# Causal linear cross-attention by Toeplitz matmuls, then a gated quantised feed-forward layer

A Trainium2 kernel in raw Bass, and a series of changes to it. Each change is traced through the code, then its result is given.

The kernel handles 16 heads in four blocks of four, and software-pipelines the attention of block `i` with the feed-forward layer of block `i - 1`: a prologue, a loop over `i` = 1 and 2, and an unrolled tail. Per block, key products made mostly on gpsimd pass through Toeplitz matmuls into two `conv` buffers, are multiplied by normalised, transposed queries on the vector engine, and are summed by transposes into the PSUM bank `turn`. The attention result is added to `x_sb`, normalised again, split into two fp16 parts and sent through gate and up matmuls in six chunks; `hidden` is split into `h_hi` and `h_lo` before the down matmuls, whose scaled result is added to `x_sb` and stored. All ordering between engines is by counting semaphores, where `wait` compares against `block * per_block + offset`. The five semaphores in `credited` start at one, so waits on them ask for one more than the real number of increments.

## The inputs

The reference program's inputs, by name, type and shape:

~~~text
x: float32 [8, 128, 256]
ctx_2048: float32 [8, 128, 256]
L0_xattn_ssm_kernel: float32 [16, 256]
L0_xattn_D: float32 [16]
L0_ffn_wq_gate: int32 [704, 256]
L0_ffn_s_gate: float32 [704]
L0_ffn_wq_up: int32 [704, 256]
L0_ffn_s_up: float32 [704]
L0_ffn_wq_down: int32 [256, 704]
L0_ffn_s_down: float32 [256]
~~~

## The kernel

This version passes the check below.

~~~python
from contextlib import ExitStack
import concourse.bass as bass
from concourse import mybir
F32 = mybir.dt.float32
F32R = mybir.dt.float32r
F16 = mybir.dt.float16
I32 = mybir.dt.int32
ALU = mybir.AluOpType
ACT = mybir.ActivationFunctionType
P = 128
B, H, C, L = 8, 16, 8, 256
HID = 704
ZERO_POINT = 128.0
EPS = 1e-5
HALVES = L // P
EXT = C + C // 2
PAIRS = C * (C // 2) + C // 2
COLS = B * PAIRS
TILE_HEADS = P // (B * C)
BLOCK_HEADS = 2 * TILE_HEADS
TILES = H // TILE_HEADS
BLOCKS = H // BLOCK_HEADS
ROWS = 2 * P
CHUNKS = -(-HID // P)
WARM_UP = 20
CHANNEL = B * TILE_HEADS
SPARE = 3 * CHANNEL
BACK = 4 * P + SPARE
CROSS = BACK + 3 * (P + SPARE)
TERMS = CROSS + P
SLOT_AT = [0, P, 2 * P, 3 * P, BACK, BACK + P + SPARE, BACK + 2 * (P + SPARE), CROSS]
def view(ap, offset, dims):
    return bass.AP(ap.tensor, ap.offset + offset, [list(ap.ap[0])] + [list(d) for d in dims])
def chunk_size(t):
    return min(P, HID - t * P)
def build(nc, x, ctx_ext, taps, skip, wg_t, s_gate, wu_t, s_up, wd_t, s_down, taps_pad, out):
    with ExitStack() as ctx:
        def sb(name, shape, dt=F32):
            return ctx.enter_context(nc.sbuf_tensor(name, shape, dt))
        def sem(name):
            return ctx.enter_context(nc.semaphore(name))
        x_sb = sb("x_sb", [P, TILES, L])
        k_ext = sb("k_ext", [P, H, HALVES, EXT * B])
        products = sb("products", [P, H, HALVES * COLS])
        windows = sb("windows", [P, BLOCK_HEADS, L])
        toeplitz = sb("toeplitz", [P, BLOCK_HEADS, L])
        taps_sb = sb("taps_sb", [H, P + L])
        skip_all = sb("skip_all", [P, H])
        anti = sb("anti", [P, P])
        skip_sb = sb("skip_sb", [H, 1])
        ident = sb("ident", [P, P])
        zeros = sb("zeros", [P, 2 * P], F16)
        q_rows = sb("q_rows", [P, 2, L])
        q_ext = sb("q_ext", [P, 2, TILE_HEADS * HALVES * EXT * B])
        terms = sb("terms", [P, 2, HALVES * TERMS])
        ident16 = sb("ident16", [P, P], F16)
        f_rows = sb("f_rows", [P, 2, L])
        f_row_parts = sb("f_row_parts", [P, 2, 2, L], F16)
        f_parts = sb("f_parts", [P, 2, HALVES, ROWS], F16)
        stats_q = sb("stats_q", [P, TILES, 6])
        moments_q = sb("moments_q", [P, TILES, 2])
        variance_q = sb("variance_q", [P, TILES])
        rstd_q = sb("rstd_q", [P, TILES])
        stats_f = sb("stats_f", [P, 2, 6])
        moments_f = sb("moments_f", [P, 2, 2])
        variance_f = sb("variance_f", [P, 2])
        rstd_f = sb("rstd_f", [P, 2])
        minus_half = sb("minus_half", [P, TILES])
        wg_int = sb("wg_int", [P, HALVES, HID], I32)
        wu_int = sb("wu_int", [P, HALVES, HID], I32)
        wd_int = sb("wd_int", [P, CHUNKS, L], I32)
        wg = sb("wg", [P, HALVES, HID], F16)
        wu = sb("wu", [P, HALVES, HID], F16)
        wd = sb("wd", [P, CHUNKS, L], F32R)
        sg_sb = sb("sg_sb", [P, CHUNKS])
        su_sb = sb("su_sb", [P, CHUNKS])
        sd_sb = sb("sd_sb", [P, L])
        gate_act = sb("gate_act", [P, CHUNKS, ROWS])
        hidden = sb("hidden", [P, CHUNKS, ROWS])
        h_hi = sb("h_hi", [P, CHUNKS, ROWS], F32R)
        h_lo = sb("h_lo", [P, CHUNKS, ROWS], F32R)
        ffn_out = sb("ffn_out", [P, 2, L])
        BANK = 512
        conv = [ctx.enter_context(nc.psum_tensor(f"conv{n}", [P, 2 * BANK], F32)) for n in range(2)]
        HALF0 = BANK - COLS
        turn = ctx.enter_context(nc.psum_tensor("turn", [P, BANK], F32))
        turn16 = turn[:, :].bitcast(F16).rearrange("p (n c l) -> p n c l", n=4, c=HALVES)[:, 0:2]
        gate_up = [ctx.enter_context(nc.psum_tensor(f"gate_up{n}", [P, 2, ROWS], F32)) for n in range(2)]
        down = ctx.enter_context(nc.psum_tensor("down", [P, 2, L], F32))
        taps_loaded = sem("taps_loaded")
        taps_ready = sem("taps_ready")
        taps_stored = sem("taps_stored")
        windows_loaded = [sem("window0_loaded"), sem("windows_loaded")]
        skip_loaded = sem("skip_loaded")
        windows_ready = sem("windows_ready")
        toeplitz_loaded = [sem(f"toeplitz_loaded{s}") for s in range(BLOCK_HEADS)]
        x0_loaded, x_loaded = sem("x0_loaded"), sem("x_loaded")
        k_loaded = [sem("k_head0_loaded"), sem("k_block0_loaded"), sem("k_block1_loaded"), sem("k_loaded")]
        w_loaded = [sem("wg_loaded"), sem("wu_loaded"), sem("wd_loaded")]
        w_ready = sem("w_ready")
        zeros_ready = sem("zeros_ready")
        ident_zeroed, ident_ready, anti_ready = sem("ident_zeroed"), sem("ident_ready"), sem("anti_ready")
        first_made = sem("first_made")
        made = sem("made")
        conv_done = sem("conv_done")
        half_ready = sem("half_ready")
        q_stats = sem("q_stats")
        q_moments = sem("q_moments")
        q_variance = sem("q_variance")
        q_rstd = sem("q_rstd")
        q_normed = sem("q_normed")
        q_turned = sem("q_turned")
        q_ready = sem("q_ready")
        terms_ready = sem("terms_ready")
        summed = sem("summed")
        x1_steps = sem("x1_steps")
        f_rstd = sem("f_rstd")
        f_steps = sem("f_steps")
        f_normed = sem("f_normed")
        f_turned = sem("f_turned")
        f_ready = sem("f_ready")
        gate_up_done = sem("gate_up_done")
        gate_act_ready = sem("gate_act_ready")
        hidden_ready = sem("hidden_ready")
        h_hi_ready = sem("h_hi_ready")
        h_lo_ready = sem("h_lo_ready")
        chunk_down = sem("chunk_down")
        waited = sem("waited")
        out_scaled = sem("out_scaled")
        out_ready = sem("out_ready")
        out_stored = sem("out_stored")
        credited = (chunk_down, hidden_ready, h_lo_ready, out_ready, out_scaled)
        def wait(eng, semaphore, per_block, block, offset):
            credit = 1 if semaphore in credited else 0
            if not isinstance(block, int) or per_block * block + offset > 0:
                eng.wait_ge(semaphore, block * per_block + (offset + credit))
        def wait_place(eng, semaphore, per_block, block, offset):
            wait(eng, semaphore, per_block, block, offset if isinstance(block, int) else max(offset, 0))
        def multiply_pairs(eng, n, done):
            k = k_ext[:, bass.ds(n, 1)]
            o = products[:, bass.ds(n, 1)]
            eng.tensor_tensor(
                view(o, 0, [[COLS, HALVES], [C * B, 4], [1, C * B]]),
                view(k, 0, [[EXT * B, HALVES], [0, 4], [1, C * B]]),
                view(k, 0, [[EXT * B, HALVES], [B, 4], [1, C * B]]), ALU.mult)
            eng.tensor_tensor(
                view(o, 4 * C * B, [[COLS, HALVES], [1, 4 * B]]),
                view(k, 0, [[EXT * B, HALVES], [1, 4 * B]]),
                view(k, 4 * B, [[EXT * B, HALVES], [1, 4 * B]]), ALU.mult).then_inc(done, 1)
        def subtract_high(eng, i, t):
            m = chunk_size(t)
            wait(eng, h_hi_ready, CHUNKS, i, t + 1)
            wait_place(eng, chunk_down, CHUNKS, i, t + 1 - CHUNKS)
            eng.tensor_tensor(h_lo[0:m, t, :], hidden[0:m, t, :], h_hi[0:m, t, :],
                              ALU.subtract).then_inc(h_lo_ready, 1)
        def add_ffn(eng, i, r):
            x1 = x_sb[:, bass.ds(i * 2 + r, 1), :]
            wait(eng, out_scaled, 2, i, r + 1)
            eng.tensor_tensor(x1, x1, ffn_out[:, r:r + 1, :], ALU.add).then_inc(out_ready, 1)
        def gate_up_of(i, t):
            if isinstance(i, int) and i == BLOCKS - 1 and t >= 2:
                n, half = divmod(t - 2, 2)
                return conv[n][:, half * BANK:(half + 1) * BANK].rearrange("p (n l) -> p n l", n=2)
            return gate_up[t % 2][:, :, :]
        block = ctx.enter_context(nc.Block())
        @block.sync
        def _(sp):
            def load_toeplitz(i, s):
                src = bass.AP(taps_pad.tensor, (i * BLOCK_HEADS + s) * (P + L) + 1, [[1, P], [1, L]])
                sp.dma_start(toeplitz[:, s, :], src).then_inc(toeplitz_loaded[s], 16)
            def store(i, r):
                wait(sp, out_ready, 2, i, r + 1)
                sp.dma_start(out_at(i, r), x_at(i, r)).then_inc(out_stored, 16)
            def out_at(i, r):
                return out[bass.ds((i * 2 + r) * P, P), :]
            def x_at(i, r):
                return x_sb[:, bass.ds(i * 2 + r, 1), :]
            sp.dma_start(k_ext[:, 0:1], ctx_ext[:, 0:1]).then_inc(k_loaded[0], 16)
            sp.dma_start(skip_all[:, :], skip.rearrange("h a -> (h a)").partition_broadcast(P)).then_inc(skip_loaded, 16)
            sp.dma_start(k_ext[:, 1:BLOCK_HEADS], ctx_ext[:, 1:BLOCK_HEADS]).then_inc(k_loaded[1], 16)
            sp.dma_start(windows[:, 1:, :],
                         bass.AP(taps.tensor, P + L + 1, [[1, P], [P + L, BLOCK_HEADS - 1], [1, L]]))\
                .then_inc(windows_loaded[1], 16)
            sp.dma_start(taps_sb[:, :], taps).then_inc(taps_loaded, 16)
            sp.dma_start(skip_sb[:, :], skip).then_inc(taps_loaded, 16)
            heads = slice(BLOCK_HEADS, 2 * BLOCK_HEADS)
            sp.dma_start(k_ext[:, heads], ctx_ext[:, heads]).then_inc(k_loaded[2], 16)
            sp.dma_start(x_sb[:, 2:TILES, :], x[ROWS:, :].rearrange("(t p) l -> p t l", p=P)).then_inc(x_loaded, 16)
            sp.wait_ge(taps_ready, 1)
            sp.dma_start(taps_pad, taps_sb[:, :]).then_inc(taps_stored, 16)
            sp.wait_ge(taps_stored, 16)
            for s in range(BLOCK_HEADS):
                load_toeplitz(1, s)
            sp.dma_start(wg_int[:, :, :], wg_t.rearrange("(c p) n -> p c n", p=P)).then_inc(w_loaded[0], 16)
            sp.dma_start(wu_int[:, :, :], wu_t.rearrange("(c p) n -> p c n", p=P)).then_inc(w_loaded[1], 16)
            heads = slice(2 * BLOCK_HEADS, H)
            sp.dma_start(k_ext[:, heads], ctx_ext[:, heads]).then_inc(k_loaded[3], 16)
            full = (CHUNKS - 1) * P
            sp.dma_start(wd_int[:, 0:CHUNKS - 1, :],
                         wd_t[0:full, :].rearrange("(t p) n -> p t n", p=P)).then_inc(w_loaded[2], 16)
            sp.dma_start(wd_int[0:HID - full, CHUNKS - 1, :], wd_t[full:HID, :]).then_inc(w_loaded[2], 16)
            sp.dma_start(sg_sb[:, :], s_gate).then_inc(w_loaded[2], 16)
            sp.dma_start(su_sb[:, :], s_up).then_inc(w_loaded[2], 16)
            sp.dma_start(sd_sb[:, :], s_down.partition_broadcast(P)).then_inc(w_loaded[2], 16)
            def reload(i):
                for s in range(BLOCK_HEADS):
                    wait(sp, conv_done, BLOCK_HEADS, i, s + 1)
                    load_toeplitz(i + 1, s)
            with sp.Fori(1, BLOCKS - 1) as i:
                reload(i)
                store(i - 1, 0)
                store(i - 1, 1)
            for i in range(BLOCKS - 2, BLOCKS):
                store(i, 0)
                store(i, 1)
            sp.wait_ge(out_stored, 16 * TILES)
        @block.gpsimd
        def _(pool):
            for semaphore in credited:
                pool.sem_inc(semaphore, 1)
            nc.gpsimd.memset(minus_half[:, :], -0.5).then_inc(half_ready, 1)
            nc.gpsimd.memset(ident[:, :], 0.0).then_inc(ident_zeroed, 1)
            nc.gpsimd.memset(anti[:, :], 0.0).then_inc(ident_zeroed, 1)
            pool.wait_ge(half_ready, 1)
            pool.wait_ge(ident_zeroed, 2)
            nc.gpsimd.affine_select(out=anti[:, :], in_=anti[:, :], compare_op=ALU.not_equal, fill=1.0,
                                    base=1 - P, pattern=[[1, P]], channel_multiplier=1).then_inc(anti_ready, 1)
            nc.gpsimd.affine_select(out=ident[:, :], in_=ident[:, :], compare_op=ALU.not_equal, fill=1.0,
                                    base=0, pattern=[[-1, P]], channel_multiplier=1).then_inc(ident_ready, 1)
            pool.wait_ge(ident_ready, 1)
            nc.gpsimd.tensor_copy(ident16[:, :], ident[:, :]).then_inc(ident_ready, 1)
            def root(base, power, result, done):
                nc.gpsimd.tensor_tensor(result, base, power, ALU.pow).then_inc(done, 1)
            def root_q(tiles, count):
                pool.wait_ge(q_variance, count)
                root(variance_q[:, tiles], minus_half[:, tiles], rstd_q[:, tiles], q_rstd)
            def root_f(i, r):
                wait(pool, x1_steps, 8, i, 4 * r + 4)
                wait(pool, f_normed, 2, i, r - 1)
                root(variance_f[:, r:r + 1], minus_half[:, 0:1], rstd_f[:, r:r + 1], f_rstd)
            def low_hidden(i, t):
                subtract_high(nc.gpsimd, i, t)
            def make(n):
                multiply_pairs(nc.gpsimd, n, made)
            def step(i):
                n = BLOCK_HEADS * i + BLOCK_HEADS
                low_hidden(i - 1, 0)
                make(n)
                low_hidden(i - 1, 1)
                make(n + 1)
                low_hidden(i - 1, 2)
                root_f(i, 0)
                low_hidden(i - 1, 3)
                make(n + 2)
                root_f(i, 1)
                low_hidden(i - 1, 4)
                make(n + 3)
                low_hidden(i - 1, 5)
                add_ffn(nc.gpsimd, i - 1, 0)
                add_ffn(nc.gpsimd, i - 1, 1)
            def last_step(i):
                low_hidden(i - 1, 0)
                root_f(i, 0)
                low_hidden(i - 1, 1)
                root_f(i, 1)
                for t in range(2, CHUNKS):
                    low_hidden(i - 1, t)
                add_ffn(nc.gpsimd, i - 1, 0)
                add_ffn(nc.gpsimd, i - 1, 1)
            root_q(slice(0, 2), 1)
            pool.wait_ge(k_loaded[1], 16)
            make(2)
            make(3)
            pool.wait_ge(k_loaded[2], 16)
            make(4)
            make(5)
            root_q(slice(2, TILES), 2)
            root_f(0, 0)
            make(6)
            root_f(0, 1)
            make(7)
            pool.wait_ge(k_loaded[3], 16)
            with pool.Fori(1, BLOCKS - 1) as i:
                step(i)
            last_step(BLOCKS - 1)
        @block.scalar
        def _(act):
            def evict_q(i, r):
                wait(act, q_turned, 2, i, r + 1)
                wait(act, terms_ready, BLOCK_HEADS, i, 2 * r + 2 - BLOCK_HEADS)
                o, src = q_ext[:, r, :], turn[:, :]
                half, head = EXT * B, HALVES * EXT * B
                nc.scalar.activation(
                    view(o, 0, [[head, TILE_HEADS], [half, HALVES], [1, C * B]]),
                    view(src, 0, [[1, TILE_HEADS], [P, HALVES], [TILE_HEADS, C * B]]), ACT.Copy)
                nc.scalar.activation(
                    view(o, C * B, [[head, TILE_HEADS], [half, HALVES], [1, 4 * B]]),
                    view(src, 0, [[1, TILE_HEADS], [P, HALVES], [TILE_HEADS, 4 * B]]),
                    ACT.Copy).then_inc(q_ready, 1)
            def evict_f(i, r):
                wait(act, f_turned, 2, i, r + 1)
                nc.scalar.activation(f_parts[:, :, :, r * P:(r + 1) * P], turn16, ACT.Copy).then_inc(f_ready, 1)
            def gate(i, t):
                m = chunk_size(t)
                wait(act, gate_up_done, CHUNKS, i, t + 1)
                wait_place(act, hidden_ready, CHUNKS, i, t + 1 - CHUNKS)
                nc.scalar.activation(gate_act[0:m, t, :], gate_up_of(i, t)[0:m, 0, :], ACT.Silu,
                                     scale=sg_sb[0:m, t:t + 1]).then_inc(gate_act_ready, 1)
            def hidden_high(i, t):
                m = chunk_size(t)
                wait(act, hidden_ready, CHUNKS, i, t + 1)
                wait_place(act, chunk_down, CHUNKS, i, t + 1 - CHUNKS)
                nc.scalar.activation(h_hi[0:m, t, :], hidden[0:m, t, :], ACT.Copy).then_inc(h_hi_ready, 1)
            def convert(weights, integers):
                return nc.scalar.activation(weights, integers, ACT.Copy, bias=-ZERO_POINT)
            def convert_gate_up():
                act.wait_ge(w_loaded[0], 16)
                convert(wg[:, :, :], wg_int[:, :, :])
                act.wait_ge(w_loaded[1], 16)
                convert(wu[:, :, :], wu_int[:, :, :]).then_inc(w_ready, 1)
            def convert_down():
                act.wait_ge(w_loaded[2], 5 * 16)
                convert(wd[:, 0:CHUNKS - 1, :], wd_int[:, 0:CHUNKS - 1, :])
                m = chunk_size(CHUNKS - 1)
                convert(wd[0:m, CHUNKS - 1, :], wd_int[0:m, CHUNKS - 1, :]).then_inc(w_ready, 1)
            def step(i, current, following):
                if current and not following:
                    evict_q(i, 1)
                gate(i - 1, 0)
                if following:
                    evict_q(i, 1)
                gate(i - 1, 1)
                hidden_high(i - 1, 0)
                gate(i - 1, 2)
                hidden_high(i - 1, 1)
                gate(i - 1, 3)
                hidden_high(i - 1, 2)
                gate(i - 1, 4)
                hidden_high(i - 1, 3)
                gate(i - 1, 5)
                if current:
                    evict_f(i, 0)
                hidden_high(i - 1, 4)
                if current:
                    evict_f(i, 1)
                if following:
                    evict_q(i + 1, 0)
                hidden_high(i - 1, 5)
            act.dma_start(windows[:, 0, :], bass.AP(taps.tensor, 1, [[1, P], [1, L]])).then_inc(windows_loaded[0], 16)
            act.dma_start(x_sb[:, 0:2, :], x[0:ROWS, :].rearrange("(t p) l -> p t l", p=P)).then_inc(x0_loaded, 16)
            nc.scalar.preload_act_table(ACT.Silu)
            evict_q(0, 0)
            evict_q(0, 1)
            convert_gate_up()
            evict_f(0, 0)
            evict_f(0, 1)
            evict_q(1, 0)
            convert_down()
            with act.Fori(1, BLOCKS - 1) as i:
                step(i, True, True)
            step(BLOCKS - 1, True, False)
            step(BLOCKS, False, False)
        @block.vector
        def _(dve):
            dve.memset(zeros[:, :], 0.0).then_inc(zeros_ready, 1)
            def first_window(s):
                dve.scalar_tensor_tensor(out=windows[:, s, 0:P], in0=anti[:, :], scalar=skip_all[:, s:s + 1],
                                         in1=windows[:, s, 0:P], op0=ALU.mult, op1=ALU.add).then_inc(windows_ready, 1)
            def tile_of(i, r):
                return x_sb[:, bass.ds(i * 2 + r, 1), :].rearrange("p t l -> p (t l)")
            def variances_q(tiles, count):
                for t in tiles:
                    last = dve.bn_stats(stats_q[:, t, :], x_sb[:, t, :])
                last.then_inc(q_stats, 1)
                dve.wait_ge(q_stats, count)
                for t in tiles:
                    last = dve.bn_aggr(moments_q[:, t, :], stats_q[:, t, :])
                last.then_inc(q_moments, 1)
                dve.wait_ge(q_moments, count)
                dve.tensor_scalar(variance_q[:, tiles[0]:tiles[-1] + 1],
                                  view(moments_q[:, tiles[0], :], 1, [[2, len(tiles)]]), EPS, None,
                                  ALU.add).then_inc(q_variance, 1)
            def norm_q(i, r):
                tile = bass.ds(i * 2 + r, 1)
                wait(dve, q_turned, 2, i, r - 1)
                dve.tensor_scalar(q_rows[:, r, :], tile_of(i, r),
                                  moments_q[:, tile, 0:1].rearrange("p t c -> p (t c)"), rstd_q[:, tile],
                                  ALU.subtract, ALU.mult).then_inc(q_normed, 1)
            def wait_apart(semaphore, per_block, i, offset):
                wait(dve, semaphore, per_block, i, offset)
                dve.sem_inc(waited, 1)
            def add_attention(i, r):
                x1 = tile_of(i, r)
                wait(dve, summed, 2, i, r + 1)
                dve.tensor_tensor(x1, x1, turn[:, 0:L], ALU.add).then_inc(x1_steps, 1)
                wait_apart(x1_steps, 8, i, 4 * r + 1)
                dve.bn_stats(stats_f[:, r, :], x1).then_inc(x1_steps, 1)
                wait_apart(x1_steps, 8, i, 4 * r + 2)
                dve.bn_aggr(moments_f[:, r, :], stats_f[:, r, :]).then_inc(x1_steps, 1)
                wait(dve, x1_steps, 8, i, 4 * r + 3)
                dve.tensor_scalar(variance_f[:, r:r + 1], moments_f[:, r, 1:2], EPS, None,
                                  ALU.add).then_inc(x1_steps, 1)
            def norm_f(i, r):
                wait(dve, f_rstd, 2, i, r + 1)
                dve.tensor_scalar(f_rows[:, r, :], tile_of(i, r), moments_f[:, r, 0:1], rstd_f[:, r:r + 1],
                                  ALU.subtract, ALU.mult).then_inc(f_steps, 1)
                wait(dve, f_steps, 4, i, 2 * r + 1)
                wait(dve, f_turned, 2, i, r - 1)
                dve.tensor_copy(f_row_parts[:, r, 0, :], f_rows[:, r, :]).then_inc(f_steps, 1)
                wait(dve, f_steps, 4, i, 2 * r + 2)
                dve.tensor_tensor(f_row_parts[:, r, 1, :], f_rows[:, r, :], f_row_parts[:, r, 0, :],
                                  ALU.subtract).then_inc(f_normed, 1)
            def multiply_terms(i, s):
                r, h = s // TILE_HEADS, s % TILE_HEADS
                wait(dve, conv_done, BLOCK_HEADS, i, s + 1)
                if h == 0:
                    wait(dve, q_ready, 2, i, r + 1)
                    wait(dve, summed, 2, i, r - 1)
                y = conv[s % 2][:, :]
                q = q_ext[:, r, :]
                z = terms[:, r, :]
                half = EXT * B
                q0 = h * HALVES * half
                to = TILE_HEADS
                dve.tensor_tensor(view(z, h, [[TERMS, HALVES], [P, 4], [to, C * B]]),
                                  view(y, HALF0, [[COLS, HALVES], [C * B, 4], [1, C * B]]),
                                  view(q, q0, [[half, HALVES], [B, 4], [1, C * B]]), ALU.mult)
                dve.tensor_tensor(view(z, h + BACK + CHANNEL,
                                       [[TERMS, HALVES], [P + SPARE + CHANNEL, 3], [to, C * B]]),
                                  view(y, HALF0 + C * B, [[COLS, HALVES], [C * B, 3], [1, C * B]]),
                                  view(q, q0, [[half, HALVES], [0, 3], [1, C * B]]), ALU.mult)
                dve.tensor_tensor(view(z, h + BACK - 2 * CHANNEL,
                                       [[TERMS, HALVES], [P + SPARE + CHANNEL, 3], [to, 3 * B]]),
                                  view(y, HALF0 + (C + 5) * B, [[COLS, HALVES], [C * B, 3], [1, 3 * B]]),
                                  view(q, q0 + 5 * B, [[half, HALVES], [0, 3], [1, 3 * B]]), ALU.mult)
                dve.tensor_tensor(view(z, h + CROSS, [[TERMS, HALVES], [4 * CHANNEL, 2], [to, 4 * B]]),
                                  view(y, HALF0 + 4 * C * B, [[COLS, HALVES], [0, 2], [1, 4 * B]]),
                                  view(q, q0 + 4 * B, [[half, HALVES], [4 * B, 2], [1, 4 * B]]),
                                  ALU.mult).then_inc(terms_ready, 1)
            def hidden_units(i, t):
                m = chunk_size(t)
                wait(dve, gate_act_ready, CHUNKS, i, t + 1)
                wait_place(dve, h_lo_ready, CHUNKS, i, t + 1 - CHUNKS)
                dve.scalar_tensor_tensor(out=hidden[0:m, t, :], in0=gate_up_of(i, t)[0:m, 1, :],
                                         scalar=su_sb[0:m, t:t + 1], in1=gate_act[0:m, t, :],
                                         op0=ALU.mult, op1=ALU.mult).then_inc(hidden_ready, 1)
            def scale_out(i):
                wait(dve, chunk_down, CHUNKS, i, CHUNKS)
                for r in range(2):
                    wait_place(dve, out_ready, 2, i, r - 1)
                    dve.tensor_tensor(ffn_out[:, r, :], down[:, r, :], sd_sb[:, :],
                                      ALU.mult).then_inc(out_scaled, 1)
            def first_step():
                multiply_terms(0, 2)
                dve.wait_ge(x_loaded, 16)
                variances_q(range(2, TILES), 2)
                add_attention(0, 0)
                multiply_terms(0, 3)
                dve.wait_ge(q_rstd, 2)
                norm_q(1, 0)
                norm_f(0, 0)
                add_attention(0, 1)
                norm_q(1, 1)
                norm_f(0, 1)
                multiply_terms(1, 0)
                multiply_terms(1, 1)
            def step(i):
                hidden_units(i - 1, 0)
                multiply_terms(i, 2)
                hidden_units(i - 1, 1)
                multiply_terms(i, 3)
                hidden_units(i - 1, 2)
                add_attention(i, 0)
                hidden_units(i - 1, 3)
                norm_q(i + 1, 0)
                norm_f(i, 0)
                add_attention(i, 1)
                hidden_units(i - 1, 4)
                norm_q(i + 1, 1)
                norm_f(i, 1)
                hidden_units(i - 1, 5)
                multiply_terms(i + 1, 0)
                multiply_terms(i + 1, 1)
                scale_out(i - 1)
            def last_step(i):
                multiply_terms(i, 2)
                hidden_units(i - 1, 0)
                multiply_terms(i, 3)
                add_attention(i, 0)
                hidden_units(i - 1, 1)
                norm_f(i, 0)
                add_attention(i, 1)
                hidden_units(i - 1, 2)
                norm_f(i, 1)
                for t in range(3, CHUNKS):
                    hidden_units(i - 1, t)
                scale_out(i - 1)
            def last_ffn(i):
                hidden_units(i, 0)
                for t in range(1, CHUNKS):
                    hidden_units(i, t)
                    subtract_high(dve, i, t - 1)
                subtract_high(dve, i, CHUNKS - 1)
                scale_out(i)
                for r in range(2):
                    add_ffn(dve, i, r)
            dve.wait_ge(k_loaded[0], 16)
            multiply_pairs(dve, 0, first_made)
            dve.wait_ge(windows_loaded[0], 16)
            dve.wait_ge(skip_loaded, 16)
            dve.wait_ge(anti_ready, 1)
            first_window(0)
            dve.wait_ge(x0_loaded, 16)
            variances_q(range(0, 2), 1)
            dve.wait_ge(k_loaded[1], 16)
            multiply_pairs(dve, 1, first_made)
            dve.wait_ge(windows_loaded[1], 16)
            first_window(1)
            dve.wait_ge(q_rstd, 1)
            norm_q(0, 0)
            norm_q(0, 1)
            first_window(2)
            first_window(3)
            dve.wait_ge(taps_loaded, 32)
            dve.tensor_tensor(taps_sb[:, P:P + 1], taps_sb[:, P:P + 1], skip_sb[:, :], ALU.add).then_inc(taps_ready, 1)
            multiply_terms(0, 0)
            multiply_terms(0, 1)
            first_step()
            with dve.Fori(1, BLOCKS - 1) as i:
                step(i)
            last_step(BLOCKS - 1)
            last_ffn(BLOCKS - 1)
        @block.tensor
        def _(pe):
            def turn_q(i, r):
                wait(pe, q_normed, 2, i, r + 1)
                if r == 0:
                    wait(pe, f_ready, 2, i, 0)
                else:
                    wait(pe, q_ready, 2, i, 1)
                for c in range(HALVES):
                    last = nc.tensor.transpose(turn[:, c * P:(c + 1) * P], q_rows[:, r, c * P:(c + 1) * P],
                                               ident[:, :])
                last.then_inc(q_turned, 1)
            def turn_f(i, r):
                wait(pe, f_normed, 2, i, r + 1)
                if r == 0:
                    wait(pe, x1_steps, 8, i, 5)
                else:
                    wait(pe, f_ready, 2, i, 1)
                for part in range(2):
                    for c in range(HALVES):
                        last = nc.tensor.transpose(turn16[:, part, c, :],
                                                   f_row_parts[:, r, part, c * P:(c + 1) * P], ident16[:, :])
                last.then_inc(f_turned, 1)
            def convolve(i, s):
                if isinstance(i, int) and i == 0:
                    if s < 2:
                        pe.wait_ge(first_made, s + 1)
                    else:
                        pe.wait_ge(made, s - 1)
                    pe.wait_ge(windows_ready, s + 1)
                else:
                    wait(pe, made, BLOCK_HEADS, i, s - 1)
                    wait(pe, toeplitz_loaded[s], 16, i, 0)
                wait(pe, terms_ready, BLOCK_HEADS, i, s - 1)
                y = conv[s % 2]
                halves = [products[:, bass.ds(i * BLOCK_HEADS + s, 1), c * COLS:(c + 1) * COLS]
                          .rearrange("p h n -> p (h n)") for c in range(HALVES)]
                matrix = windows if isinstance(i, int) and i == 0 else toeplitz
                within, across = matrix[:, s, 0:P], matrix[:, s, P:L]
                nc.tensor.matmul(y[:, HALF0:BANK], within, halves[0], start=True, stop=True)
                nc.tensor.matmul(y[:, BANK:BANK + COLS], within, halves[1], start=True, stop=False)
                nc.tensor.matmul(y[:, BANK:BANK + COLS], across, halves[0], start=False,
                                 stop=True).then_inc(conv_done, 1)
            def sum_terms(i, r):
                wait(pe, terms_ready, BLOCK_HEADS, i, 2 * r + 2)
                if r == 0:
                    wait(pe, q_ready, 2, i, 2)
                else:
                    wait(pe, x1_steps, 8, i, 1)
                z = terms[:, r, :]
                for c in range(HALVES):
                    for slot in range(C):
                        cols = view(z, c * TERMS + SLOT_AT[slot], [[1, P]])
                        last = nc.tensor.matmul(turn[:, c * P:(c + 1) * P], cols, ident[:, :],
                                                is_transpose=True, start=(slot == 0), stop=(slot == C - 1))
                last.then_inc(summed, 1)
            def gates(i, t):
                m = chunk_size(t)
                if t == 0:
                    wait(pe, f_ready, 2, i, 2)
                if not (isinstance(i, int) and i == BLOCKS - 1 and t >= 2):
                    wait_place(pe, hidden_ready, CHUNKS, i, t - 1)
                for n, w in enumerate((wg, wu)):
                    for c in range(HALVES):
                        for part in range(2):
                            last = nc.tensor.matmul(gate_up_of(i, t)[0:m, n, :], w[:, c, t * P:t * P + m],
                                                    f_parts[:, part, c, :], start=(c == 0 and part == 0),
                                                    stop=(c == HALVES - 1 and part == 1))
                last.then_inc(gate_up_done, 1)
            def downs(i, t):
                m = chunk_size(t)
                wait(pe, h_lo_ready, CHUNKS, i, t + 1)
                if t == 0:
                    pe.wait_ge(w_ready, 2)
                    wait_place(pe, out_scaled, 2, i, 0)
                for r in range(2):
                    for part in (h_hi, h_lo):
                        last = nc.tensor.matmul(down[:, r, :], part[0:m, t, r * P:(r + 1) * P], wd[0:m, t, :],
                                                start=(t == 0 and r == 0 and part is h_hi),
                                                stop=(t == CHUNKS - 1 and part is h_lo), skip_group_check=True)
                last.then_inc(chunk_down, 1)
            def warm_up():
                pe.wait_ge(zeros_ready, 1)
                for n in range(WARM_UP):
                    nc.tensor.matmul(turn[:, 0:2 * P], zeros[:, 0:P], zeros[:, :], start=True, stop=True)
            def first_step():
                convolve(0, 0)
                pe.wait_ge(ident_ready, 2)
                turn_q(0, 0)
                convolve(0, 1)
                turn_q(0, 1)
                convolve(0, 2)
                sum_terms(0, 0)
                convolve(0, 3)
                convolve(1, 0)
                sum_terms(0, 1)
                convolve(1, 1)
                turn_f(0, 0)
                turn_f(0, 1)
                turn_q(1, 0)
            def step(i):
                turn_q(i, 1)
                gates(i - 1, 0)
                convolve(i, 2)
                gates(i - 1, 1)
                convolve(i, 3)
                gates(i - 1, 2)
                downs(i - 1, 0)
                sum_terms(i, 0)
                gates(i - 1, 3)
                downs(i - 1, 1)
                sum_terms(i, 1)
                gates(i - 1, 4)
                downs(i - 1, 2)
                convolve(i + 1, 0)
                gates(i - 1, 5)
                turn_f(i, 0)
                downs(i - 1, 3)
                turn_f(i, 1)
                turn_q(i + 1, 0)
                convolve(i + 1, 1)
                downs(i - 1, 4)
                downs(i - 1, 5)
            def last_step(i):
                turn_q(i, 1)
                convolve(i, 2)
                gates(i - 1, 0)
                convolve(i, 3)
                sum_terms(i, 0)
                gates(i - 1, 1)
                sum_terms(i, 1)
                gates(i - 1, 2)
                downs(i - 1, 0)
                gates(i - 1, 3)
                downs(i - 1, 1)
                gates(i - 1, 4)
                downs(i - 1, 2)
                gates(i - 1, 5)
                turn_f(i, 0)
                downs(i - 1, 3)
                turn_f(i, 1)
                downs(i - 1, 4)
                downs(i - 1, 5)
            def last_ffn(i):
                for t in range(CHUNKS):
                    gates(i, t)
                for t in range(CHUNKS):
                    downs(i, t)
            warm_up()
            first_step()
            pe.wait_ge(w_ready, 1)
            with pe.Fori(1, BLOCKS - 1) as i:
                step(i)
            last_step(BLOCKS - 1)
            last_ffn(BLOCKS - 1)
def kernel(x, ctx_2048, L0_xattn_ssm_kernel, L0_xattn_D, L0_ffn_wq_gate, L0_ffn_s_gate, L0_ffn_wq_up,
           L0_ffn_s_up, L0_ffn_wq_down, L0_ffn_s_down):
    import numpy as np
    import concourse.bacc as bacc
    from concourse.bass_utils import run_bass_kernel_spmd
    rows = np.asarray(x).reshape(B, TILES, TILE_HEADS, C, L).transpose(1, 3, 0, 2, 4).reshape(TILES * P, L)
    k = np.asarray(ctx_2048).reshape(B, H, C, HALVES, P)[..., ::-1].transpose(4, 1, 3, 2, 0)
    k = np.concatenate([k, k[:, :, :, :4]], axis=3).reshape(P, H, HALVES, EXT * B)
    taps = np.zeros((H, P + L), np.asarray(L0_xattn_ssm_kernel).dtype)
    taps[:, P:] = np.asarray(L0_xattn_ssm_kernel)
    def columns(s):
        padded = np.zeros(CHUNKS * P, np.asarray(s).dtype)
        padded[:HID] = np.asarray(s)
        return padded.reshape(CHUNKS, P).T
    arrays = {
        "x": rows,
        "ctx_ext": k,
        "taps": taps,
        "skip": np.asarray(L0_xattn_D).reshape(H, 1),
        "wg_t": np.asarray(L0_ffn_wq_gate).T,
        "s_gate": columns(L0_ffn_s_gate),
        "wu_t": np.asarray(L0_ffn_wq_up).T,
        "s_up": columns(L0_ffn_s_up),
        "wd_t": np.asarray(L0_ffn_wq_down).T,
        "s_down": np.asarray(L0_ffn_s_down),
    }
    arrays = {name: np.ascontiguousarray(a) for name, a in arrays.items()}
    nc = bacc.Bacc("TRN2", target_bir_lowering=False, num_devices=1)
    args = [nc.dram_tensor(name, a.shape, mybir.dt.from_np(a.dtype), kind="ExternalInput").ap()
            for name, a in arrays.items()]
    taps_pad = nc.dram_tensor("taps_pad", (H, P + L), F32).ap()
    out = nc.dram_tensor("out", (H * B * C, L), F32, kind="ExternalOutput").ap()
    build(nc, *args, taps_pad, out)
    got = run_bass_kernel_spmd(nc, [arrays], core_ids=[0]).results[0]["out"]
    return np.asarray(got).reshape(TILES, C, B, TILE_HEADS, L).transpose(2, 0, 3, 1, 4).reshape(B, H * C, L)
~~~

## The check

Each version is built for the chip and then run in the instruction-level simulator with its race detector on. The run must end, and the outputs must be finite and agree with the reference within bounds. A version can fail by a data race (a PSUM bank conflict among them), a semaphore race, a deadlock, NaN or inf, wrong values, a read of memory that it has not written, or a refusal by the build. The simulator fills memory that was never written with NaN and refuses most reads of bytes that still belong to an earlier tile.

## Change 1, to the kernel above

This one passes the check and is taken as given; a later change starts from it.

~~~diff
--- before.py
+++ after.py
@@ -324,10 +324,8 @@
                 m = chunk_size(CHUNKS - 1)
                 convert(wd[0:m, CHUNKS - 1, :], wd_int[0:m, CHUNKS - 1, :]).then_inc(w_ready, 1)
             def step(i, current, following):
-                if current and not following:
-                    evict_q(i, 1)
                 gate(i - 1, 0)
-                if following:
+                if current:
                     evict_q(i, 1)
                 gate(i - 1, 1)
                 hidden_high(i - 1, 0)
~~~

## Change 2, to the kernel above

~~~diff
--- before.py
+++ after.py
@@ -345,7 +345,12 @@
                     evict_f(i, 1)
                 if following:
                     evict_q(i + 1, 0)
-                hidden_high(i - 1, 5)
+            def last_ffn(i):
+                gate(i, 0)
+                for t in range(1, CHUNKS):
+                    gate(i, t)
+                    hidden_high(i, t - 1)
+                hidden_high(i, CHUNKS - 1)
             act.dma_start(windows[:, 0, :], bass.AP(taps.tensor, 1, [[1, P], [1, L]])).then_inc(windows_loaded[0], 16)
             act.dma_start(x_sb[:, 0:2, :], x[0:ROWS, :].rearrange("(t p) l -> p t l", p=P)).then_inc(x0_loaded, 16)
             nc.scalar.preload_act_table(ACT.Silu)
~~~

The change takes `hidden_high(i - 1, 5)` out of the scalar engine's `step` and defines a function `last_ffn` with gates and high parts for one block. Two things are to be checked: whether `h_hi_ready` still rises by `CHUNKS` for every block that `subtract_high` waits on, and whether chunk 5 of `h_hi` is written before `subtract_high` and `downs` read it.

`hidden_high` holds the only `then_inc(h_hi_ready, 1)`, and the changed `step` calls it for chunks 0 to 4. The scalar program still ends with `step(BLOCKS, False, False)`; its `last_ffn` is defined but has no call. After the trip with `i` = 1, `h_hi_ready` is therefore 5, while gpsimd's `low_hidden(0, 5)` waits for 6.

Five low parts and the credit leave `h_lo_ready` at 6. `downs(0, 5)`, the last call of the tensor engine's trip, waits for 7. The scalar engine enters its second trip, where `gate(1, 0)` wants `gate_up_done` at 7; it holds 6, and the seventh increment belongs to `gates(1, 0)`, queued behind `downs(0, 5)`. The sixth `h_hi_ready` could come only from `hidden_high(1, 0)`, queued behind that gate. Tensor waits on gpsimd, gpsimd on scalar, scalar on tensor, and the vector engine stops in `scale_out(0)` for `chunk_down`.

At the second place, chunk 5 of `h_hi` has no writer left, a second fault. The count stops `subtract_high` before it can read those unwritten bytes.

Verdict: it deadlocks.

Result: the version deadlocked.

~~~text
DeadlockException: Deadlock detected!
simulate(): machine quiescent with 13 timeline(s) still parked — deadlock:
  Core 0: PE waits for PL, PL waits for ACT, ACT waits for PE.
  The program has branches, so an instruction said to be still to come may never run.
  Core 0: PE is stuck at I-1464 (Matmult, kernel.py:615): h_lo_ready (Sem148) is 6 and must be >= 7. PL I-237 (TensorTensor, kernel.py:154) adds 1 on each pass of its loop, and PL is stuck in that loop at I-391; 17 more instructions would add to it.
  Core 0: PL is stuck at I-391 (EventSemaphore, just before kernel.py:154): h_hi_ready (Sem147) is 5 and must be >= 6. ACT I-504 (Activation, kernel.py:313) adds 1 on each pass of its loop, and ACT is stuck in that loop at I-485; 14 more instructions would add to it.
[cut]
~~~

## Change 3, on top of change 1

~~~diff
--- before.py
+++ after.py
@@ -248,14 +248,14 @@
                 make(n)
                 low_hidden(i - 1, 1)
                 make(n + 1)
+                root_f(i, 0)
                 low_hidden(i - 1, 2)
-                root_f(i, 0)
                 low_hidden(i - 1, 3)
-                make(n + 2)
                 root_f(i, 1)
                 low_hidden(i - 1, 4)
+                make(n + 2)
+                low_hidden(i - 1, 5)
                 make(n + 3)
-                low_hidden(i - 1, 5)
                 add_ffn(nc.gpsimd, i - 1, 0)
                 add_ffn(nc.gpsimd, i - 1, 1)
             def last_step(i):
@@ -274,10 +274,11 @@
             pool.wait_ge(k_loaded[2], 16)
             make(4)
             make(5)
-            root_q(slice(2, TILES), 2)
             root_f(0, 0)
+            root_q(slice(2, 4), 2)
             make(6)
             root_f(0, 1)
+            root_q(slice(4, TILES), 3)
             make(7)
             pool.wait_ge(k_loaded[3], 16)
             with pool.Fori(1, BLOCKS - 1) as i:
@@ -324,26 +325,25 @@
                 m = chunk_size(CHUNKS - 1)
                 convert(wd[0:m, CHUNKS - 1, :], wd_int[0:m, CHUNKS - 1, :]).then_inc(w_ready, 1)
             def step(i, current, following):
-                gate(i - 1, 0)
                 if current:
                     evict_q(i, 1)
-                gate(i - 1, 1)
-                hidden_high(i - 1, 0)
-                gate(i - 1, 2)
-                hidden_high(i - 1, 1)
-                gate(i - 1, 3)
-                hidden_high(i - 1, 2)
-                gate(i - 1, 4)
-                hidden_high(i - 1, 3)
-                gate(i - 1, 5)
+                for t in range(CHUNKS - 1):
+                    gate(i - 1, t)
+                    hidden_high(i - 1, t)
+                gate(i - 1, CHUNKS - 1)
                 if current:
                     evict_f(i, 0)
-                hidden_high(i - 1, 4)
+                hidden_high(i - 1, CHUNKS - 1)
                 if current:
                     evict_f(i, 1)
                 if following:
                     evict_q(i + 1, 0)
-                hidden_high(i - 1, 5)
+            def last_ffn(i):
+                gate(i, 0)
+                for t in range(1, CHUNKS):
+                    gate(i, t)
+                    hidden_high(i, t - 1)
+                hidden_high(i, CHUNKS - 1)
             act.dma_start(windows[:, 0, :], bass.AP(taps.tensor, 1, [[1, P], [1, L]])).then_inc(windows_loaded[0], 16)
             act.dma_start(x_sb[:, 0:2, :], x[0:ROWS, :].rearrange("(t p) l -> p t l", p=P)).then_inc(x0_loaded, 16)
             nc.scalar.preload_act_table(ACT.Silu)
@@ -357,7 +357,7 @@
             with act.Fori(1, BLOCKS - 1) as i:
                 step(i, True, True)
             step(BLOCKS - 1, True, False)
-            step(BLOCKS, False, False)
+            last_ffn(BLOCKS - 1)
         @block.vector
         def _(dve):
             dve.memset(zeros[:, :], 0.0).then_inc(zeros_ready, 1)
@@ -450,18 +450,20 @@
                                       ALU.mult).then_inc(out_scaled, 1)
             def first_step():
                 multiply_terms(0, 2)
-                dve.wait_ge(x_loaded, 16)
-                variances_q(range(2, TILES), 2)
                 add_attention(0, 0)
                 multiply_terms(0, 3)
+                dve.wait_ge(x_loaded, 16)
+                variances_q(range(2, 4), 2)
                 dve.wait_ge(q_rstd, 2)
                 norm_q(1, 0)
                 norm_f(0, 0)
                 add_attention(0, 1)
                 norm_q(1, 1)
                 norm_f(0, 1)
+                variances_q(range(4, TILES), 3)
                 multiply_terms(1, 0)
                 multiply_terms(1, 1)
+                dve.wait_ge(q_rstd, 3)
             def step(i):
                 hidden_units(i - 1, 0)
                 multiply_terms(i, 2)
@@ -478,8 +480,8 @@
                 norm_f(i, 1)
                 hidden_units(i - 1, 5)
                 multiply_terms(i + 1, 0)
+                scale_out(i - 1)
                 multiply_terms(i + 1, 1)
-                scale_out(i - 1)
             def last_step(i):
                 multiply_terms(i, 2)
                 hidden_units(i - 1, 0)
@@ -642,14 +644,14 @@
                 sum_terms(i, 1)
                 gates(i - 1, 4)
                 downs(i - 1, 2)
-                convolve(i + 1, 0)
                 gates(i - 1, 5)
                 turn_f(i, 0)
+                convolve(i + 1, 0)
+                turn_f(i, 1)
                 downs(i - 1, 3)
-                turn_f(i, 1)
+                downs(i - 1, 4)
                 turn_q(i + 1, 0)
                 convolve(i + 1, 1)
-                downs(i - 1, 4)
                 downs(i - 1, 5)
             def last_step(i):
                 turn_q(i, 1)
~~~

The change reorders steps on four engines, splits the second `variances_q` and `root_q` into two groups, and gives the scalar engine a `last_ffn`. Two things are to be checked: whether the new orders of `root_f`, `low_hidden`, `hidden_high`, `convolve` and `scale_out` leave no circular wait, and whether each `rstd_q` group is complete before the `norm_q` that reads it.

`root_f(i, 0)` needs `add_attention(i, 0)`, hence `sum_terms(i, 0)`, behind no down matmul but `downs(i - 1, 0)`; `low_hidden(i - 1, 0)` is earlier on gpsimd. `root_f(i, 1)` hangs likewise on `downs(i - 1, 1)`, with `low_hidden(i - 1, 1)` earlier. Each gate t + 1 now waits, through `hidden_high(i - 1, t)`, for `hidden_units(i - 1, t)`. For t = 1 to 4 the vector calls ahead of that need tensor work behind at most `gates(i - 1, t - 1)`; for t = 4 they also need `root_f(i, 0)`, and those ahead of `hidden_units(i - 1, 5)` need `root_f(i, 1)`. `convolve(i + 1, 0)` needs `made` and `terms_ready` at 4i + 3, from `make(n)` and `multiply_terms(i, 2)`. `scale_out(i - 1)` needs `downs(i - 1, 5)`, behind `convolve(i + 1, 1)`, which needs no vector call after `multiply_terms(i, 3)`. In the tail `sum_terms(3, 0)` stands before `gates(2, 1)`, `sum_terms(3, 1)` before `gates(2, 2)`, and each `root_f(3, r)` right behind `low_hidden(2, r)`, so the same chain holds; each `hidden_high` of `last_ffn` follows the gate that its hidden chunk needs. No circle forms.

In the prologue `add_attention(0, 0)` feeds `root_f(0, 0)`, then `variances_q(range(2, 4), 2)` feeds `root_q(slice(2, 4), 2)`; `norm_q(1, 0)` follows `q_rstd` 2. `add_attention(0, 1)` and the third `variances_q` precede the wait for 3, and the loop's first `norm_q` reads tile 4 after it.

Verdict: it passes the check.

Result: the version passed the check.

## Change 4, on top of change 3

~~~diff
--- before.py
+++ after.py
@@ -357,7 +357,7 @@
             with act.Fori(1, BLOCKS - 1) as i:
                 step(i, True, True)
             step(BLOCKS - 1, True, False)
-            last_ffn(BLOCKS - 1)
+            step(BLOCKS, False, False)
         @block.vector
         def _(dve):
             dve.memset(zeros[:, :], 0.0).then_inc(zeros_ready, 1)
~~~

For the final block the scalar engine calls `step(BLOCKS, False, False)` in place of `last_ffn(BLOCKS - 1)`, so each `hidden_high` up to chunk 4 directly follows its own `gate`. Two things are to be checked: whether that order and the vector engine's `last_ffn` can both advance without waiting on each other in a circle, and whether `h_hi_ready` still receives `CHUNKS` increments for the final block.

`gates(3, 0)` to `gates(3, 5)` precede all of `downs(3, t)` on the tensor engine. The first two wait for at most 18 real hidden increments, none from block 3, and chunks 2 to 5 carry no hidden wait, so `gate_up_done` reaches 24 without any block-3 hidden unit. `step(4, False, False)` runs `gate(3, t)`, then `hidden_high(3, t)`, which needs `hidden_units(3, t)`. The vector engine's `hidden_units(3, t)` needs that same gate, and the `subtract_high` before it, for t of 2 or more, handles chunk t - 2, whose `hidden_high` precedes `gate(3, t)`. The chain goes gate t, hidden t, high t, gate t + 1, with no edge back. The `chunk_down` waits concern `downs(2, t)`, which stand before `gates(3, 0)` on the tensor engine.

Inside `step` the block index `i - 1` is the integer 3, so `gate_up_of` picks, for t of 2 or more, the same `conv` banks that `gates(3, t)` wrote. The loop covers chunks 0 to 4, and `hidden_high(i - 1, CHUNKS - 1)` adds the sixth. `h_hi_ready` goes from 18 to 24, the value that `subtract_high(dve, i, CHUNKS - 1)` waits for.

Verdict: it passes the check.

Result: the version passed the check.

## Change 5, on top of change 3

~~~diff
--- before.py
+++ after.py
@@ -450,10 +450,10 @@
                                       ALU.mult).then_inc(out_scaled, 1)
             def first_step():
                 multiply_terms(0, 2)
+                dve.wait_ge(x_loaded, 16)
+                variances_q(range(2, TILES), 2)
                 add_attention(0, 0)
                 multiply_terms(0, 3)
-                dve.wait_ge(x_loaded, 16)
-                variances_q(range(2, 4), 2)
                 dve.wait_ge(q_rstd, 2)
                 norm_q(1, 0)
                 norm_f(0, 0)
~~~

In the vector engine's `first_step`, the `x_loaded` wait and second `variances_q` move ahead of `add_attention(0, 0)`, now covering tiles 2 to `TILES`; the third call stays. Two things are to be checked: whether rewriting `stats_q`, `moments_q` and `variance_q` for tiles 4 onward is ordered after their earlier accesses, and whether the moved call completes without needing gpsimd's `root_f(0, 0)`.

The moved call writes `stats_q`, `moments_q` and `variance_q` for tiles 2 to 7 and reads the first two itself, with waits for `q_stats` and `q_moments` at 2 in between. Its last instruction raises `q_variance` to 2. gpsimd's `root_q(slice(2, 4), 2)` waits for that, reads columns 2 and 3 only, and raises `q_rstd` to 2. The vector engine waits for this before `norm_q(1, 0)`, so when the third call begins, every earlier access to tiles 4 onward has finished. `root_q(slice(4, TILES), 3)` waits for `q_variance` 3 and reads only the rewritten columns. The inputs are unchanged, since `add_attention(0, r)` writes tiles 0 and 1.

The moved call waits for `x_loaded`, from a sync-queue load issued before that queue's first wait, and for two counts that it raises itself. No gpsimd increment is involved. `add_attention(0, 0)` then brings `x1_steps` to 4, which releases `root_f(0, 0)` and the `root_q` behind it, before the vector engine asks for `q_rstd` 2. `add_attention(0, 1)` and the third call likewise precede the wait for 3.

Verdict: it passes the check.

Result: the version passed the check.
